# A change to a kernel

A Trainium2 kernel in raw Bass. Each change is traced through the code before it is run; then its result is given, and at the end why.

## The inputs

From the reference program:

~~~python
kernel_name = 'mk_adaln_d1_jaxref_r4_8db7de'
~~~

The reference program's inputs, by name, type and shape:

~~~text
L0_attn_in_features: float32 [8, 512, 256]
L0_attn_q_proj_weight: float32 [256, 256]
L0_attn_k_proj_weight: float32 [256, 256]
L0_attn_v_proj_weight: float32 [256, 256]
L0_attn_o_proj_weight: float32 [256, 256]
L0_ffn_ln_g: float32 [256]
L0_ffn_ln_b: float32 [256]
L0_ffn_wq: float32 [256, 256]
L0_ffn_wk: float32 [256, 256]
L0_ffn_wv: float32 [256, 256]
L0_ffn_wo: float32 [256, 256]
L0_ffn_gate_w: float32 [8, 256]
L0_ffn_w1: float32 [8, 256, 1024]
L0_ffn_b1: float32 [8, 1024]
L0_ffn_w2: float32 [8, 1024, 256]
L0_ffn_b2: float32 [8, 256]
L0_c: float32 [8, 256]
L0_wmod: float32 [256, 1536]
~~~

## The kernel

This version passes the check below. Parts that the changes do not touch are left out, as marked.

~~~python
from contextlib import ExitStack
import numpy as np
# ... lines 3 to 8 stand in the diff
ACT = mybir.ActivationFunctionType
AX_X = mybir.AxisListType.X
P = 128
LN_EPS = 1e-5
GATE_MIN = 0.25
# ... lines 14 to 40 stand in the diff
        if out and part == out[-1][1] + out[-1][2]:
            out[-1][2] += 1
        else:
            out.append([g, part, 1])
    return out
PIECES = {"qk": 2, "v": 2, "attention_out": 2, "ffn_sum": 2, "expert_in": 2, "expert_out": 8}
SLOTS = GROUP
def in_pieces(*item):
    return [(*item, part) for part in range(PIECES[item[0]])]
def attention(main, lead, beside, handed=(), hand_on=None):
    out, waiting = [], {at: [item] for at, item in handed}
    count = max(len(main), len(lead))
    early = set()
    for p in range(count):
        for k in range(SLOTS):
            if p < len(lead) and k not in early:
                out.append(("maxima", *lead[p], k))
            early.discard(k)
            if p < len(main):
                off, a, s = main[p]
                out.append(("scores", off, a, s, k))
            out += waiting.pop((p, k), [])
            for item in beside.pop(p * SLOTS + k, []):
                if item[0] == "maxima_early":
                    if p + 1 < len(lead):
                        early.add(item[1])
                        out.append(("maxima", *lead[p + 1], item[1]))
                elif item[0] == "values_early":
                    early.add("values")
                    out.append(("values", *main[p]))
                else:
                    out.append(item)
        if p < len(main) and "values" in early:
            early.discard("values")
        elif p < len(main):
            waiting.setdefault((p + 1, VALUES_SLOT), []).append(("values", *main[p]))
        if p < len(main):
# ... lines 78 to 84 stand in the diff
        else:
            hand_on += [((p - count, k), (i[0], i[1] - 1, *i[2:])) for i in waiting[p, k]]
    for slot in sorted(beside):
        assert slot >= count * SLOTS
        out += [item for item in beside[slot] if not item[0].endswith("_early")]
    return out
def place(plan, at, items, every=1):
    for n, item in enumerate(items):
        plan.setdefault(at + n * every, []).append(item)
def place_pieces(plan, ats, items):
    for at, item in zip(ats, items, strict=True):
# ... lines 96 to 103 stand in the diff
    for piece, item in enumerate(layernorm_items(off, n)):
        place(plan, at + piece // together, [item])
def features_items(off, n):
    return [("to_features", off, n, c) for c in range(2)]
def v_items(a, off):
# ... lines 109 to 113 left out
def place_experts(plan, off, at):
# ... lines 115 to 117 left out
    for j, start in ((0, at + 12), (1, at + 12 + 4 * SLOTS)):
# ... lines 119 to 127 left out
        if j == 0:
            plan[start + 14].append(("load_expert_out", off, 1))
def sections():
    start = [("load_x", 0), *layernorm_items(0, 0)]
    before = [("load_mod", 0), *features_items(0, 0), ("load_x", 1)]
    for item in v_items(0, 0) + qk_items(0, 0):
# ... lines 134 to 140 stand in the diff
    place(beside, 18, [("stacks", 1, 0)])
    place(beside, 36, [("stacks", 1, 1)])
    for item in v_items(0, 1):
        beside.setdefault(67, []).extend(in_pieces(*item))
    place(beside, 76, [("head_features", 0, 0, 0), ("head_features", 0, 0, 1)])
    place_pieces(beside, (78, 80), out_items(0))
    place(beside, 82, [("load_residual", 1)])
    place_layernorm(beside, 82, 0, 1, 4)
    place(beside, 87, [("ffn_input", 0, 0), ("ffn_input", 0, 1), ("load_mod", 1)])
# ... lines 150 to 152 left out
    place_pieces(beside, (98, 100), v_items(1, 0))
    place_pieces(beside, (103, 106, 109, 112), qk_items(1, 0))
# ... lines 155 to 162 stand in the diff
    place(beside, 2, [("bias_part", 0, 0), ("bias_columns", 0)])
    place(beside, 12, [("head_features", 1, 0, 0), ("head_features", 1, 0, 1)], 2)
# ... lines 165 to 178 left out
    place(beside, 103, [("stacks", 2, 1)])
    place_pieces(beside, (108, 112, 117, 121), qk_items(1, 1))
    place(beside, n1 + 7, [("stacks", 1, 2), ("keep_v", 1)])
# ... lines 182 to 191 stand in the diff
    place(beside, 12, [("head_features", 1, 0, 0), ("head_features", 1, 0, 1)], 2)
    place_pieces(beside, (15, 18), out_items(1))
    place_layernorm(beside, 20, 1, 1, 2)
    place(beside, 29, [("ffn_input", 1, 0), ("ffn_input", 1, 1)])
# ... lines 196 to 201 left out
    for u, at in zip(UNITS[1], (88, 103, 135, 167), strict=True):
        place(beside, at, [("stacks", 1, u)])
    place(beside, n1 + 3, [("keep_v", 1)])
    place_experts(beside, 0, n1 + 12)
# ... lines 206 to 212 stand in the diff
def banks_of(item):
    kind = item[0]
    if kind == "scores":
        return ["scores%d" % (item[4] % 2)]
    if kind == "maxima":
        return ["max%d" % ((GROUP * item[3] + item[4]) % 3)]
    if kind in ("max_rows", "normalise", "head_features", "attention_out"):
# ... lines 220 to 222 left out
    if kind in ("to_features", "qk", "v", "ffn_sum", "expert_out"):
# ... lines 224 to 227 left out
BANKS = ("scores0", "scores1", "max0", "max1", "max2", "out", "misc", "side")
def number_fills(plan):
    begun = dict.fromkeys(BANKS, 0)
    fills, per_loop = {}, {}
    for name, items in plan:
        count = dict.fromkeys(BANKS, 0)
# ... lines 234 to 251 left out
        for bank in BANKS:
            begun[bank] += turns * count[bank]
    return fills, per_loop
def build(nc, x, wq1, wk1, wv1, wo1, ln_g, ln_b, wq2, wk2, wv2, wo2, w1, b1, w2, b2, c, wmod, out):
    _, S, D = x.shape
    E, _, F = w1.shape
    T = S // P
    C = D // P
    FT = F // P
    EXP_TOK = S // 2
# ... lines 262 to 272 stand in the diff
            return ctx.enter_context(nc.sbuf_tensor(name, shape, dt))
        def psum(name, shape):
            return ctx.enter_context(nc.psum_tensor(name, shape, F32))
        def sem(name):
            return ctx.enter_context(nc.semaphore(name))
        region = {b: psum("bank_" + b, [P, 512])[:, :] for b in BANKS}
        outb, misc = region["out"], region["misc"]
# ... lines 280 to 287 stand in the diff
        w_o = [sb("wo%d" % a, [P, C, D]) for a in range(2)]
        w_in = sb("w_in", [P, C, F])
        w_out = sb("w_out", [P, FT, D])
        v_next = sb("v_next", [P, T, HEADS[1], WIDTH[1]])
        x_in = sb("x_in", [P, T, D])
        x_again = sb("x_again", [P, T, D])
        x1 = sb("x1", [P, T, D])
        x_res = sb("x_res", [P, T, D])
        normed = [sb("normed%d" % n, [P, T, D]) for n in range(2)]
        ffn_x = normed[1]
# ... lines 298 to 309 stand in the diff
        heads_T = sb("heads_T", [P, C, S])
        expert_xT = sb("expert_xT", [P, C, S])
        hidden_T = sb("hidden_T", [P, FT, EXP_TOK])
        y_out = sb("y_out", [P, 2, 2, D])
# ... lines 314 to 323 left out
        mean_var = sb("mean_var", [P, 3, T, 2])
        rstd = sb("rstd", [P, 3, T])
# ... lines 326 to 340 stand in the diff
        drained = {b: sem("drained_" + b) for b in BANKS}
        const_made = sem("const_made")
# ... lines 343 to 348 left out
        pro_drained = sem("pro_drained")
        gate_step = sem("gate_step")
        mod_rows_made = sem("mod_rows_made")
# ... lines 352 to 357 stand in the diff
        gate_loaded = sem("gate_loaded")
# ... lines 359 to 363 left out
        moments_made = [sem("moments_made%d" % n) for n in range(3)]
# ... lines 365 to 372 stand in the diff
        max_stored = [[sem("max_stored%d%d" % (a, n)) for n in range(2)] for a in range(2)]
        masked_made = sem("masked_made")
        values_done = [sem("values_done%d" % a) for a in range(2)]
# ... lines 376 to 386 left out
        def number(fill, turn):
            bank, n = fill
            return n if turn is None else turn * per_loop[bank] + n
        def wait(eng, semaphore, value):
            if isinstance(value, int) and value <= 0:
                return
            eng.wait_ge(semaphore, value)
        def wait_apart(eng, semaphore, value):
            wait(eng, semaphore, value)
            if not isinstance(value, int):
                eng.sem_inc(waits_passed, 1)
        def filled_by(name, item):
            return fills[name, item] if (name, item) in fills else fills[name, (*item, 0)]
        def walk(eng, share, in_pieces=False, notes=None, start=False):
            notes = {} if notes is None else notes
            for name, items in plan:
                if (name == "start") != start:
                    continue
                if not in_pieces:
                    items = [i[:-1] if i[0] in PIECES else i for i in items
                             if i[0] not in PIECES or i[-1] == PIECES[i[0]] - 1]
                if name == "loop":
                    noted = dict(notes)
                    with eng.Fori(0, LOOPS) as turn:
                        for item in items:
                            if item[0] in share:
                                share[item[0]](turn + item[1] if item[1] else turn, turn, filled_by(name, item), *item[2:])
                    for key, (bank, n) in notes.items():
                        assert noted.get(key, (bank, n - per_loop[bank])) == (bank, n - per_loop[bank])
                        notes[key] = (bank, n + (LOOPS - 1) * per_loop[bank])
                else:
                    for item in items:
                        if item[0] in share:
                            share[item[0]](item[1] + (LOOPS if name == "after" else 0), None, filled_by(name, item), *item[2:])
        def previous(a, b):
# ... lines 422 to 450 stand in the diff
        def _(sp):
# ... lines 452 to 460 left out
            def load_mod(b, turn, f):
                wait_apart(sp, ffn_x_made, T * b)
                sp.dma_start(mod_bc[:, :, :].rearrange("p v d -> p (v d)"),
                             mod_dram[b, 0:3 * D].partition_broadcast(P)).then_inc(mod_loaded, 16)
            def load_gate(b, turn, f):
                wait_apart(sp, y_made, 2 * b + 1)
                sp.dma_start(gb_bc[:, :], mod_dram[b, 3 * D:4 * D].partition_broadcast(P)).then_inc(gate_loaded, 16)
# ... lines 468 to 472 left out
            def load_expert_in(b, turn, f, j):
# ... lines 474 to 476 left out
                else:
                    bank, _ = hidden_fill[0]
                    wait_apart(sp, filled[bank], number(hidden_fill[0], turn) + 1)
                sp.dma_start(w_in[:, :, :], w1[e].rearrange("(c p) n -> p c n", p=P)).then_inc(w_in_loaded, 16)
            def load_expert_out(b, turn, f, j):
                e = (b * 2 + j) % E
# ... lines 483 to 518 stand in the diff
                sp.dma_start(half, y_out[:, j, :, :]).then_inc(y_stored[j], 16)
            walk(sp, {"load_x": load_x}, start=True)
# ... lines 521 to 527 left out
            sp.dma_start(stage_b1[0:E * FT, :], b1.rearrange("e (f p) -> (e f) p", p=P)).then_inc(weights_in, 16)
            for i, w in enumerate((wq1, wk1, wv1, wo1)):
# ... lines 530 to 542 stand in the diff
            for j in range(2):
                sp.wait_ge(y_stored[j], 16 * BATCHES + 1)
        @block.gpsimd
        def _(pool):
# ... lines 547 to 549 left out
            for a in range(2):
                pool.memset(v_tile[a][:, :, :, WIDTH[a]:WIDTH[a] + 1], 1.0).then_inc(const_made, 1)
            pool.wait_ge(const_made, 5)
            pool.affine_select(out=ident[:, :], in_=ident[:, :], compare_op=ALU.not_equal, fill=1.0, base=0,
# ... lines 554 to 600 stand in the diff
                    return
                bank, _ = f[0]
                wait_apart(pool, drained[bank], number(f[0], turn) + 1)
                q0 = (s % T) * P
# ... lines 605 to 607 left out
            def ffn_input(b, turn, f, half):
# ... lines 609 to 614 left out
            def attention_out(b, turn, f, half):
                (bank, _), = f
                rows = slice(2 * half, 2 * half + 2)
                wait(pool, residual_loaded, 16 * (b + 1))
                wait(pool, drained[bank], number(f[0], turn) + 1)
                pool.tensor_tensor(x1[:, rows, :], x1[:, rows, :], x_again[:, rows, :], ALU.add).then_inc(x1_made, 1)
            def expert_out(b, turn, f, j):
                (bank, _), = f
                wait(pool, res_made, T * (b + 1))
                wait(pool, drained[bank], number(f[0], turn) + 1)
                pool.tensor_tensor(y_out[:, j, :, :], y_out[:, j, :, :], x_res[:, 2 * j:2 * j + 2, :], ALU.add)\
                    .then_inc(y_made, 1)
            def bias_part(b, turn, f, piece):
# ... lines 628 to 631 left out
                for j in range(2):
# ... lines 633 to 639 stand in the diff
            act.wait_ge(small_in, 64)
            nc.scalar.activation(silu[:, 0, :, :], c_T[:, :, :], ACT.Exp, scale=-1.0).then_inc(silu_exp, 1)
# ... lines 642 to 651 stand in the diff
                d = WIDTH[a]
                dst = v_tile[0] if a == 0 else v_next
                nc.scalar.activation(dst[:, 2 * half:2 * half + 2, :, 0:d],
                                     region[bank].rearrange("p (t h d) -> p t h d", t=2, d=d), ACT.Copy)\
                    .then_inc(drained[bank], 1)
            def to_features(b, turn, f, n, cc):
# ... lines 658 to 660 left out
                wait(act, filled[bank], number(f[0], turn) + 1)
                if n == 1:
                    nc.scalar.activation(ffn_xT_next[:, cc, :], region[bank], ACT.Copy).then_inc(drained[bank], 1)
                else:
                    nc.scalar.activation(act_T[:, cc, :], region[bank], ACT.Identity, bias=lnb_T[:, cc:cc + 1],
                                         scale=lng_T[:, cc:cc + 1]).then_inc(drained[bank], 1)
            def scores(b, turn, f, a, s, k):
                q0 = (s % T) * P if CAUSAL[a] else 0
                if k == 0:
                    if s >= 2:
                        wait(act, values_done[a], steps_of[a] * b + s - 1)
                    else:
                        other, count = previous(a, b)
                        wait(act, values_done[other], steps_of[other] * count - 1 + s)
                bank, _ = f[0]
                wait(act, filled[bank], number(f[0], turn) + 1)
                nc.scalar.activation(probs[s % 2][:, k, q0:S], region[bank][:, q0:S], ACT.Exp,
                                     scale=float(WIDTH[a]) ** -0.5).then_inc(drained[bank], 1)
            def values(b, turn, f, a, s):
# ... lines 680 to 684 left out
                groups = [h // GROUP for h in HEADS]
                if g >= 2:
                    wait(act, sums_inverted[a], groups[a] * b + g - 1)
                else:
                    other, count = previous(a, b)
# ... lines 690 to 698 left out
            def gelu(b, turn, f, j, n):
                bank, _ = hidden_fill[n]
# ... lines 701 to 715 left out
            def keep_x(b, turn, f):
                if sum_fill:
                    bank, _ = sum_fill[0]
# ... lines 719 to 724 left out
        def _(pe):
# ... lines 726 to 731 left out
            for i in range(4):
                for ic in range(C):
                    if n >= 2:
                        pe.wait_ge(pro_drained, n - 1)
# ... lines 736 to 740 left out
            pe.wait_ge(pro_drained, n - 1)
            pe.transpose(maxb[0][:, 0:E * FT], stage_b1[0:E * FT, :], ident[0:E * FT, 0:E * FT]).then_inc(pro_filled, 1)
# ... lines 743 to 751 left out
            for k in range(2 * C):
                for cc in range(C):
                    ins = pe.matmul(region["side"][:, k * BATCHES:(k + 1) * BATCHES], stages[0][:, cc, k * P:(k + 1) * P],
                                    silu[:, 0, cc, :], start=(cc == 0), stop=(cc == C - 1))
            ins.then_inc(pro_filled, 1)
# ... lines 757 to 762 stand in the diff
            def to_features(b, turn, f, n, cc):
                (bank, _), = f
                start_fill(f[0], turn)
                if n == 1:
                    wait(pe, ffn_x_made, T * (b + 1))
                    src = ffn_x
                else:
                    wait(pe, normed_made[n], T * (b + 1))
                    src = normed[n % 2]
                for t in range(T):
                    ins = pe.transpose(region[bank][:, t * P:(t + 1) * P], src[:, t, cc * P:(cc + 1) * P], ident[:, :])
                ins.then_inc(filled[bank], 1)
            def wait_drained(fs, turn, into=None):
                for bank, n in {bank: (bank, n) for bank, n in sorted(fs)}.values():
                    if bank != into:
                        wait(pe, drained[bank], number((bank, n), turn) + 1)
# ... lines 779 to 782 left out
            def qk(b, turn, f, a, t, oc, cc):
                (bank, _), = f
                if cc == 0:
                    if t == 0 and oc == 0:
                        wait_drained([features_fill[2 * a, c2] for c2 in range(C)], turn, bank)
                    start_fill(f[0], turn)
                ins = pe.matmul(region[bank], w_qkv[a][t][:, cc, oc * P:(oc + 1) * P], act_T[:, cc, :],
                                start=(cc == 0), stop=(cc == C - 1))
                if cc == C - 1:
                    ins.then_inc(filled[bank], 1)
            def v(b, turn, f, a, half, k):
# ... lines 794 to 799 left out
                for cc in range(C):
                    ins = pe.matmul(region[bank][:, k * D:(k + 1) * D], act_T[:, cc, t * P:(t + 1) * P],
                                    w_qkv[a][2][:, cc, :], start=(cc == 0), stop=(cc == C - 1))
# ... lines 803 to 819 stand in the diff
                start_fill(f[0], turn)
                pe.transpose(misc[0:GROUP * T, 0:P], neg_max[:, g % 2, :], ident[:, :]).then_inc(filled["misc"], 1)
# ... lines 822 to 836 stand in the diff
                g, kt = s // T, s % T
                q0 = kt * P if CAUSAL[a] else 0
                if kt == 0:
# ... lines 840 to 842 left out
                bank, _ = scores_fill[s % 2]
                wait(pe, drained[bank], number(scores_fill[s % 2], turn) + 1)
                if CAUSAL[a]:
                    wait(pe, masked_made, T * HEADS[a] // GROUP * b + s + 1)
# ... lines 847 to 850 left out
                ins.then_inc(values_done[a], 1)
            def normalise(b, turn, f, a, g):
                wait(pe, drained["out"], out_number(b, a, g) + 1)
# ... lines 854 to 856 left out
                ins.then_inc(filled["misc"], 1)
            def out_number(b, a, g):
                first, second = (h // GROUP for h in HEADS)
                other, count = previous(a, b)
# ... lines 861 to 915 left out
            def expert_out(b, turn, f, j, part):
# ... lines 917 to 921 left out
                k, first = part // 4, part % 4 * 2
# ... lines 923 to 932 left out
        def _(dve):
# ... lines 934 to 953 left out
            def layernorm(b, turn, f, n, piece):
                src = (x_in, x1, ffn_x)[n]
                dst = normed[n % 2]
# ... lines 957 to 973 left out
                else:
# ... lines 975 to 977 left out
                    for t in range(2 * half, 2 * half + 2):
                        v.tensor_scalar(dst[:, t, :], src[:, t, :], mean_var[:, n, t, 0:1], rstd[:, n, t:t + 1],
                                        ALU.subtract, ALU.mult).then_inc(normed_made[n], 1)
            def to_features(b, turn, f, n, cc):
# ... lines 982 to 987 left out
                wait(dve, filled[bank], number(f[0], turn) + 1)
                if cc == 0:
                    wait(dve, mod_cur_made, b + 1)
                v.tensor_scalar(act_T[:, cc, :], region[bank], mod_cur[:, C + cc:C + cc + 1], mod_cur[:, cc:cc + 1],
                                ALU.mult, ALU.add).then_inc(drained[bank], 1)
            def qk(b, turn, f, a, t, oc):
# ... lines 994 to 1011 stand in the diff
                                           1.0, -3e38, ALU.add, ALU.max, dst).then_inc(drained[bank], 1)
                else:
                    v.tensor_reduce(dst, region[bank], AX_X, ALU.max).then_inc(drained[bank], 1)
            def max_rows(b, turn, f, a, g):
# ... lines 1016 to 1025 stand in the diff
                groups = HEADS[a] // GROUP
                d = WIDTH[a]
                wait(dve, filled["misc"], number(f[0], turn) + 1)
                turned = misc[:, :].rearrange("p (t k r) -> p t k r", t=T, k=GROUP)
                inv = inv_sum[:, :].rearrange("p (t k) -> p t k", t=T)
                v.reciprocal(inv, turned[:, :, :, d]).then_inc(sums_inverted[a], 1)
                wait(dve, sums_inverted[a], groups * b + g + 1)
                dst = heads[:, :, g * GROUP * d:(g + 1) * GROUP * d].rearrange("p t (k d) -> p t k d", d=d)
                v.tensor_tensor(dst, turned[:, :, :, 0:d], inv.unsqueeze(3).broadcast_to([P, T, GROUP, d]), ALU.mult)\
                    .then_inc(drained["misc"], 1)
            def attention_out(b, turn, f, half):
                (bank, _), = f
                wait(dve, filled[bank], number(f[0], turn) + 1)
# ... lines 1039 to 1041 left out
                rows = slice(2 * half, 2 * half + 2)
                v.tensor_tensor(x1[:, rows, :], region[bank].rearrange("p (t d) -> p t d", t=2),
                                mod_bc[:, 0:1, :].broadcast_to([P, 2, D]), ALU.mult).then_inc(drained[bank], 1)
# ... lines 1045 to 1068 left out
            for i in range(4):
                for ic in range(C):
                    dve.wait_ge(pro_filled, n + 1)
                    src = maxb[n % 2][:, 0:D]
# ... lines 1073 to 1076 left out
                    else:
                        dst = w_qkv[0][2] if i == 2 else w_o[0]
# ... lines 1079 to 1115 left out
def kernel(**inputs):
# ... lines 1117 to 1120 left out
    for name in _INS:
        a = np.ascontiguousarray(inputs[name])
        arrays[f"in_{name}_dram"] = a
        args.append(nc.dram_tensor(f"in_{name}_dram", a.shape, mybir.dt.from_np(a.dtype), kind="ExternalInput").ap())
    for i, (shape, dtype) in enumerate(_OUTS):
        dt = mybir.dt.from_np(np.dtype(dtype))
        args.append(nc.dram_tensor(f"out_{i}_dram", shape, dt, kind="ExternalOutput").ap())
# ... lines 1128 to 1130 left out
~~~

## The check

Each version is built for the chip and then run in the instruction-level simulator with its race detector on. The run must end, and the outputs must be finite and agree with the reference within bounds. A version can fail by a data race, a semaphore race, a deadlock, NaN or inf, wrong values, a read of memory that it has not written, or a refusal by the build. The simulator fills memory that was never written with NaN and refuses most reads of bytes that still belong to an earlier tile.

## Change 1, to the kernel above

~~~diff
--- before.py
+++ after.py
@@ -3,6 +3,7 @@
 import concourse.bass as bass
 from concourse import mybir
 F32 = mybir.dt.float32
+F32R = mybir.dt.float32r
 BF16 = mybir.dt.bfloat16
 I32 = mybir.dt.int32
 ALU = mybir.AluOpType
@@ -14,27 +15,38 @@
 NEWTON = 3
 ROOT_STEPS = 3 + 3 * NEWTON
 MASKED = -1e30
-LEAD = 7
+LEAD = 8
 HEADS = (16, 32)
 WIDTH = (16, 8)
 CAUSAL = (True, False)
-Q_PARTS = ((0, 1, 2, 0, 1, 0), (0, 1, 2, 0, 1, 2, 0, 1, 2))
-K_PARTS = ((0, 0, 0, 1, 1, 2), (0, 1, 2, 1, 2, 0, 2, 0, 1))
-M_PARTS = 3
+Q_PARTS = (0, 1, 0)
+K_PARTS = (0, 0, 1)
+PRODUCTS = 3
+PARTS = 2
+TILES = (2, 4)
+TILE_ROWS = (64, 32)
 UNIT_HEADS = 8
 GROUP = 4
+PIECES_STORED = 8
 BATCHES = 8
 LOOPS = BATCHES - 2
 UNITS = ((0, 1), (2, 3, 4, 5))
-PRODUCT_ROWS = 96
-ZEROED_UNITS = (2, 3, 4)
+STACKS = 5
+STACK_OF = (0, 1, 2, 3, 4, 2)
 T_STEPS = 4
 VALUES_SLOT = 3
 ROWS_SLOT = 1
 NORMALISE_SLOT = 2
 LN_PIECES = 5 + ROOT_STEPS
 def rows_of(a):
-    return WIDTH[a] * len(Q_PARTS[a])
+    return WIDTH[a] * PRODUCTS
+def tile_of(a, k):
+    return k * TILES[a] // GROUP
+def column_of(a, g, k):
+    per = GROUP // TILES[a]
+    return g % (UNIT_HEADS // GROUP) * per + k % per
+def turned(k):
+    return (k + GROUP // 2) % GROUP
 def runs(parts):
     out = []
     for g, part in enumerate(parts):
@@ -78,7 +90,7 @@
             if s % T_STEPS == T_STEPS - 1:
                 waiting.setdefault((p + 3, NORMALISE_SLOT), []).append(("normalise", off, a, s // T_STEPS))
         if p < len(lead) and lead[p][2] % GROUP == GROUP - 1:
-            waiting.setdefault((p + 1, ROWS_SLOT), []).append(("max_rows", lead[p][0], lead[p][1], lead[p][2] // GROUP))
+            waiting.setdefault((p + 2, ROWS_SLOT), []).append(("max_rows", lead[p][0], lead[p][1], lead[p][2] // GROUP))
     for p, k in sorted(waiting):
         if hand_on is None:
             out += waiting[p, k]
@@ -96,8 +108,6 @@
         place(plan, at, in_pieces(*item))
 def steps_of_attention(off, a):
     return [(off, a, s) for s in range(T_STEPS * HEADS[a] // GROUP)]
-def heads_of_attention(off, a):
-    return [(off, a, h) for h in range(HEADS[a])]
 def layernorm_items(off, n):
     return [("layernorm", off, n, piece) for piece in range(LN_PIECES)]
 def place_layernorm(plan, at, off, n, together=1):
@@ -134,7 +144,7 @@
         before += in_pieces(*item)
     before += [("stacks", 0, 0), ("stacks", 0, 1), *layernorm_items(1, 0), *features_items(1, 0),
                ("load_residual", 0), ("load_gate", 0)]
-    ahead = heads_of_attention(0, 0) + heads_of_attention(1, 0)
+    ahead = steps_of_attention(0, 0) + steps_of_attention(1, 0)
     before += attention([], ahead[:LEAD], {})
     beside = {}
     place_pieces(beside, (1, 5, 9, 13), qk_items(0, 1))
@@ -155,8 +165,8 @@
     place(beside, 114, [("stacks", 0, 2), ("stacks", 0, 3), ("keep_v", 0), ("keep_x", 0)])
     first = []
     before += attention(steps_of_attention(0, 0) + steps_of_attention(1, 0), ahead[LEAD:], beside, hand_on=first)
-    first = [(at, (i[0], i[1] + 1, *i[2:])) for at, i in first]
-    before += attention([], heads_of_attention(0, 1)[:LEAD], {})
+    before += attention([], steps_of_attention(0, 1)[:LEAD], {}, hand_on=first)
+    first = sorted((at, (i[0], i[1] + 1, *i[2:])) for at, i in first)
     n1 = SLOTS * T_STEPS * HEADS[1] // GROUP
     beside = {}
     place(beside, 0, [("load_x", 2), ("load_expert_in", 0, 0), ("load_expert_out", 0, 0), ("stacks", 0, 4)])
@@ -182,10 +192,10 @@
     place(beside, n1 + 35, [("stacks", 1, 3)])
     place_experts(beside, 0, n1 + 12)
     place(beside, n1 + 64, [("load_gate", 1)])
-    ahead = heads_of_attention(0, 1)[LEAD:] + heads_of_attention(2, 0) + heads_of_attention(1, 1)[:LEAD]
+    ahead = steps_of_attention(0, 1)[LEAD:] + steps_of_attention(2, 0) + steps_of_attention(1, 1)[:LEAD]
     left = []
     loop = attention(steps_of_attention(0, 1) + steps_of_attention(2, 0), ahead, beside, first, left)
-    assert first == left
+    assert first == sorted(left)
     beside = {}
     place(beside, 0, [("stacks", 0, 4), ("load_expert_in", 0, 0), ("load_expert_out", 0, 0)])
     place(beside, 2, [("bias_part", 0, 0), ("bias_columns", 0)])
@@ -206,7 +216,7 @@
     place(beside, n1 + 48, [("load_gate", 1), ("load_expert_in", 1, 0), ("load_expert_out", 1, 0)])
     place(beside, n1 + 56, [("bias_part", 1, 0), ("bias_columns", 1)])
     place_experts(beside, 1, 2 * n1)
-    ahead = heads_of_attention(0, 1)[LEAD:] + heads_of_attention(1, 1)
+    ahead = steps_of_attention(0, 1)[LEAD:] + steps_of_attention(1, 1)
     after = attention(steps_of_attention(0, 1) + steps_of_attention(1, 1), ahead, beside, first)
     after = [item for item in after if item != ("keep_x", 2)]
     return (("start", start), ("before", before), ("loop", loop), ("after", after))
@@ -262,11 +272,10 @@
     assert S == 512 and D == 256 and T == 4 and C == 2 and EXP_TOK == 256
     plan = sections()
     fills, per_loop = number_fills(plan)
-    q_dram = [nc.dram_tensor("q_parts0", (2, 3, D, S), BF16, kind="Internal").ap(),
-              nc.dram_tensor("q_parts1", (2, C, 3, P, S), BF16, kind="Internal").ap()]
-    k_dram = [nc.dram_tensor("k_parts0", (2, 3, D, S), BF16, kind="Internal").ap(),
-              nc.dram_tensor("k_parts1", (2, C, 3, P, S), BF16, kind="Internal").ap()]
-    zero_dram = nc.dram_tensor("zero_rows", (PRODUCT_ROWS - rows_of(1), UNIT_HEADS * S), BF16, kind="Internal").ap()
+    q_dram = [nc.dram_tensor("q_parts0", (2, PRODUCTS, D, S), F32, kind="Internal").ap(),
+              nc.dram_tensor("q_parts1", (2, C, PRODUCTS, P, S), F32, kind="Internal").ap()]
+    k_dram = [nc.dram_tensor("k_parts0", (2, PRODUCTS, D, S), F32, kind="Internal").ap(),
+              nc.dram_tensor("k_parts1", (2, C, PRODUCTS, P, S), F32, kind="Internal").ap()]
     mod_dram = nc.dram_tensor("mod_rows", (BATCHES, 4 * D), F32, kind="Internal").ap()
     with ExitStack() as ctx:
         def sb(name, shape, dt=F32):
@@ -280,8 +289,11 @@
         ident = sb("ident", [P, P])
         causal = sb("causal", [P, S])
         zeros = sb("zeros", [P, P], BF16)
-        q_stack = [sb("q_stack%d" % n, [P, UNIT_HEADS, S], BF16) for n in range(3)]
-        k_stack = [sb("k_stack%d" % n, [P, UNIT_HEADS, S], BF16) for n in range(3)]
+        columns = [UNIT_HEADS // TILES[0 if n in UNITS[0] else 1] for n in range(STACKS)]
+        q_stacks = [sb("q_stack%d" % n, [P, columns[n], S], F32R) for n in range(STACKS)]
+        k_stacks = [sb("k_stack%d" % n, [P, columns[n], S], F32R) for n in range(STACKS)]
+        q_stack = [q_stacks[n] for n in STACK_OF]
+        k_stack = [k_stacks[n] for n in STACK_OF]
         probs = [sb("probs%d" % n, [P, GROUP, S]) for n in range(2)]
         v_tile = [sb("v_tile%d" % a, [P, T, HEADS[a], WIDTH[a] + 1]) for a in range(2)]
         w_qkv = [[sb("w%s%d" % (n, a), [P, C, D]) for n in "qkv"] for a in range(2)]
@@ -298,12 +310,10 @@
         ffn_xT_next = sb("ffn_xT_next", [P, C, S])
         ffn_xT = sb("ffn_xT", [P, C, S])
         act_T = sb("act_T", [P, C, S])
-        parts = [sb("parts%s" % n, [P, 3, C, S], BF16) for n in "qk"]
-        rest = sb("rest", [P, 2, S])
+        parts = sb("parts", [P, PARTS, C, S], F32R)
         neg_max = sb("neg_max", [P, 2, GROUP * T])
         max_row = sb("max_row", [GROUP * T, 2, P])
-        max_rest = sb("max_rest", [GROUP * T, 2, P])
-        max_parts = sb("max_parts", [GROUP * T, 2, M_PARTS, P], BF16)
+        max_parts = sb("max_parts", [GROUP * T, 2, PARTS, P], F32R)
         out_raw = sb("out_raw", [P, 2, S])
         inv_sum = sb("inv_sum", [P, T * GROUP])
         heads = sb("heads", [P, T, D])
@@ -326,15 +336,16 @@
         root = sb("root", [P, 3, 2, T])
         c_T = sb("c_T", [P, C, BATCHES])
         silu = sb("silu", [P, 3, C, BATCHES])
+        ones = y_out[0:max(TILES), 0:1, :, :].rearrange("p j t d -> p j (t d)")
         mod_row = hidden_T[0:BATCHES, 0:4, :]
         gate_tmp = hidden_T[0:BATCHES, 4:8, :].rearrange("b (k i) d -> b k i d", k=2)
         def stage(tile, at, shape):
             n = shape[0] * shape[1]
-            flat_tile = tile[:, :, :].rearrange("p a s -> p (a s)")[:, 2 * at:2 * (at + n)].bitcast(F32)
+            flat_tile = tile[:, :, :].rearrange("p a s -> p (a s)")[:, at:at + n]
             return flat_tile.rearrange("p (c d) -> p c d", c=shape[0])
-        stage_w = [stage(q_stack[i % 3], C * D * (i // 3), (C, D)) for i in range(4)]
-        stage_w2 = [stage(q_stack[i], C * D, (C, D)) for i in (1, 2)]
-        stage_b1 = stage(q_stack[0], 2 * C * D, (1, P))[:, 0, :]
+        stage_w = [stage(w_in, C * D * i, (C, D)) for i in range(4)]
+        stage_w2 = [stage(w_out, C * D * i, (C, D)) for i in range(2)]
+        stage_b1 = stage(w_out, 2 * C * D, (1, P))[:, 0, :]
         stage_mod = probs[0][:, :, :].rearrange("p a s -> p (a s)")[:, 0:C * 768].rearrange("p (c n) -> p c n", c=C)
         stage_mod2 = probs[1][:, :, :].rearrange("p a s -> p (a s)")[:, 0:C * 768].rearrange("p (c n) -> p c n", c=C)
         filled = {b: sem("filled_" + b) for b in BANKS}
@@ -352,6 +363,7 @@
         mod_stored = sem("mod_stored")
         perm_done = sem("perm_done")
         ones_made = sem("ones_made")
+        ones_in = sem("ones_in")
         waits_passed = sem("waits_passed")
         x_loaded = sem("x_loaded")
         mod_loaded = sem("mod_loaded")
@@ -365,8 +377,6 @@
         rstd_made = [sem("rstd_made%d" % n) for n in range(3)]
         normed_made = [sem("normed_made%d" % n) for n in range(3)]
         top_made = [sem("top_made%d" % a) for a in range(2)]
-        second_made = [sem("second_made%d" % a) for a in range(2)]
-        split_made = [sem("split_made%d" % a) for a in range(2)]
         parts_stored = [sem("parts_stored%d" % a) for a in range(2)]
         stack_loaded = [sem("stack_loaded%d" % u) for u in range(6)]
         max_split = [sem("max_split%d" % a) for a in range(2)]
@@ -422,29 +432,17 @@
             if a == 0:
                 return (1, b - 1) if not isinstance(b, int) or b > 1 else (0, b)
             return (0, b + 2) if not isinstance(b, int) or b + 2 <= BATCHES else (1, b)
-        def buffer_of(u, b):
-            if isinstance(b, int) and (b == 0 and u < 2 or b == BATCHES - 1 and u >= 2):
-                return (u + 1) % 3
-            return u % 3
-        def buffer_free(u, b):
+        def stack_free(u, b):
             per = 2 * T
-            one, all_one = values_done[1], steps_of[1]
-            if u < 2:
-                if isinstance(b, int) and b < 2:
-                    return values_done[0], per * b * u
-                return one, all_one * (b - 2) + per * (u + 2)
-            if isinstance(b, int) and b == BATCHES - 1:
-                return one, all_one * (b - 1) + per * u if u < 5 else all_one * b + per
-            if u == 2:
-                return (values_done[0], 2 * per) if isinstance(b, int) and b == 0 else (one, all_one * b)
-            if u == 5:
-                return one, all_one * b + per
-            return values_done[0], 2 * per * (b + 1) + per * (u - 2)
+            if u in UNITS[0]:
+                return values_done[0], steps_of[0] * b - per * (1 - u)
+            if u == UNITS[1][-1]:
+                return values_done[1], steps_of[1] * b + per
+            if isinstance(b, int):
+                return values_done[1], steps_of[1] * b - (0 if u == UNITS[1][0] else per * (5 - u))
+            return values_done[0], steps_of[0] * (b + 1) + 1
         def unit_of(a, h):
             return UNITS[a][h // UNIT_HEADS]
-        stack_dmas = [len(runs(Q_PARTS[a])) + len(runs(K_PARTS[a])) for a in (0, 0, 1, 1, 1, 1)]
-        for u in ZEROED_UNITS:
-            stack_dmas[u] += 1
         steps_of = [T * h // GROUP for h in HEADS]
         block = ctx.enter_context(nc.Block())
         @block.sync
@@ -483,36 +481,38 @@
                 wait_apart(sp, y_made, 2 * b + j + 1)
                 sp.dma_start(w_out[:, :, :], w2[e].rearrange("(f p) n -> p f n", p=P)).then_inc(w_out_loaded, 16)
             def qk(b, turn, f, a, t, oc):
-                n = 2 * t + oc
-                wait_apart(sp, split_made[a], 4 * b + n + 1)
+                bank, _ = f[0]
+                wait_apart(sp, drained[bank], number(f[0], turn) + 1)
                 dram = (q_dram, k_dram)[t][a][b % 2]
                 dst = dram[:, oc * P:(oc + 1) * P, :] if a == 0 else dram[oc]
-                sp.dma_start(dst.rearrange("i p s -> p i s"), parts[t][:, :, oc, :]).then_inc(parts_stored[a], 16)
+                dst = dst.rearrange("i p s -> p i s")
+                src = parts[:, :, oc, :].bitcast(F32)
+                for g, part, n in runs((Q_PARTS, K_PARTS)[t]):
+                    sp.dma_start(dst[:, g:g + n, :], src[:, part:part + n, :]).then_inc(parts_stored[a], 16)
             def stacks(b, turn, f, u):
                 a = 0 if u in UNITS[0] else 1
                 d = WIDTH[a]
-                buf = buffer_of(u, b)
-                wait_apart(sp, parts_stored[a], 16 * 4 * (b + 1))
-                wait_apart(sp, *buffer_free(u, b))
-                at = u % 2 * UNIT_HEADS * S
-                for dram, stack, order in ((q_dram, q_stack, Q_PARTS[a]), (k_dram, k_stack, K_PARTS[a])):
+                wait_apart(sp, parts_stored[a], 16 * PIECES_STORED * (b + 1))
+                wait_apart(sp, *stack_free(u, b))
+                at = u % 2 * UNIT_HEADS
+                per, rows = GROUP // TILES[a], rows_of(a)
+                for dram, stack in ((q_dram, q_stack), (k_dram, k_stack)):
                     src = dram[0][b % 2] if a == 0 else dram[1][b % 2, (u - 2) // 2]
-                    src = src.rearrange("i (d h) s -> (i d) (h s)", d=d)[:, at:at + UNIT_HEADS * S]
-                    dst = stack[buf][:, :, :].rearrange("p h s -> p (h s)")
-                    for g, part, n in runs(order):
-                        sp.dma_start(dst[g * d:(g + n) * d, :], src[part * d:(part + n) * d, :])\
-                          .then_inc(stack_loaded[u], 16)
-                if u in ZEROED_UNITS:
-                    sp.dma_start(k_stack[buf][rows_of(1):PRODUCT_ROWS, :, :].rearrange("p h s -> p (h s)"), zero_dram[:, :])\
-                      .then_inc(stack_loaded[u], 16)
+                    src = src.rearrange("i (d h) s -> (i d) h s", d=d)[:, at:at + UNIT_HEADS, :]
+                    src = src.rearrange("r (g t k) s -> t r g (k s)", t=TILES[a], k=per)
+                    for t in range(TILES[a]):
+                        dst = stack[u][t * TILE_ROWS[a]:t * TILE_ROWS[a] + rows, :, :].bitcast(F32)
+                        sp.dma_start(dst.rearrange("r (g k) s -> r g (k s)", k=per), src[t]).then_inc(stack_loaded[u], 16)
             def max_rows(b, turn, f, a, g):
                 groups = HEADS[a] // GROUP
                 u = unit_of(a, g * GROUP)
-                r, h = P - M_PARTS, g * GROUP % UNIT_HEADS
-                wait_apart(sp, max_split[a], 4 * groups * b + 4 * g + 4)
-                for m in range(M_PARTS):
-                    dst = q_stack[buffer_of(u, b)][r + m:r + m + 1, h:h + GROUP, :].rearrange("p h (q t) -> p (h q) t", t=P)
-                    sp.dma_start(dst, max_parts[:, g % 2, m, :]).then_inc(max_stored[a][g % 2], 16)
+                wait_apart(sp, max_split[a], 2 * groups * b + 2 * g + 2)
+                per = GROUP // TILES[a]
+                at = column_of(a, g, 0)
+                for m in range(PARTS):
+                    dst = q_stack[u][rows_of(a) + m:P:TILE_ROWS[a], at:at + per, :].bitcast(F32)
+                    sp.dma_start(dst.rearrange("t k (q c) -> t (k q) c", c=P), max_parts[:, g % 2, m, :].bitcast(F32))\
+                      .then_inc(max_stored[a][g % 2], 16)
             def expert_out(b, turn, f, j):
                 wait_apart(sp, y_made, 2 * b + j + 2)
                 half = out[b].rearrange("(j t p) d -> j p t d", j=2, p=P)[j]
@@ -530,13 +530,17 @@
                 sp.dma_start(stage_w[i], w.rearrange("(c p) n -> p c n", p=P)).then_inc(weights_in, 16)
             for w, st in ((wq2, stage_w2[0]), (wk2, stage_w2[1]), (wv2, w_qkv[1][2][:, :, :]), (wo2, w_o[1][:, :, :])):
                 sp.dma_start(st, w.rearrange("(c p) n -> p c n", p=P)).then_inc(weights_in, 16)
-            sp.wait_ge(ones_made, 4)
-            sp.dma_start(zero_dram[:, :], k_stack[0][0:PRODUCT_ROWS - rows_of(1), :, :].rearrange("p h s -> p (h s)"))\
-              .then_inc(mod_stored, 16)
+            sp.wait_ge(ones_made, 1)
+            for n in range(STACKS):
+                a = 0 if n in UNITS[0] else 1
+                for m in range(PARTS):
+                    row = k_stacks[n][rows_of(a) + m:P:TILE_ROWS[a], :, :].bitcast(F32)
+                    sp.dma_start(row, ones[0:TILES[a]].broadcast_to([TILES[a], columns[n], S])).then_inc(ones_in, 16)
             sp.wait_ge(mod_rows_made, 6)
             sp.dma_start(mod_dram[:, :], mod_row[:, :, :].rearrange("b v d -> b (v d)")).then_inc(mod_stored, 16)
-            sp.wait_ge(mod_stored, 32)
-            sp.wait_ge(ones_made, 9)
+            sp.wait_ge(mod_stored, 16)
+            sp.wait_ge(pro_drained, 9)
+            sp.wait_ge(perm_done, 4)
             walk(sp, {"load_x": load_x, "load_residual": load_residual, "load_mod": load_mod, "load_gate": load_gate,
                       "load_expert_in": load_expert_in, "load_expert_out": load_expert_out, "qk": qk,
                       "stacks": stacks, "max_rows": max_rows, "expert_in": expert_in, "expert_out": expert_out})
@@ -554,47 +558,21 @@
                                pattern=[[-1, P]], channel_multiplier=1).then_inc(const_made, 1)
             pool.affine_select(out=causal[:, S - P:S], in_=causal[:, S - P:S], compare_op=ALU.is_ge, fill=MASKED,
                                base=0, pattern=[[-1, P]], channel_multiplier=1).then_inc(const_made, 1)
-            pool.memset(k_stack[0][:, :, :], 1.0).then_inc(ones_made, 1)
-            for n in range(1, 3):
-                pool.memset(k_stack[n][:, :, :], 1.0).then_inc(ones_made, 1)
-            pool.wait_ge(ones_made, 3)
-            for n in range(3):
-                pool.memset(k_stack[n][0:P - M_PARTS, :, :], 0.0).then_inc(ones_made, 1)
-            pool.wait_ge(pro_drained, 9)
-            pool.wait_ge(perm_done, 4)
-            for n in range(3):
-                pool.memset(q_stack[n][:, :, :], 0.0).then_inc(ones_made, 1)
-            def qk(b, turn, f, a, t, oc):
-                n = 4 * b + 2 * t + oc
-                buf = (2 * t + oc) % 2
-                bank, _ = f[0]
-                wait_apart(pool, drained[bank], number(f[0], turn) + 1)
-                if t == 0 and oc == 0:
-                    other, count = previous(a, b)
-                    wait_apart(pool, parts_stored[other], 64 * count)
-                pool.tensor_copy(parts[t][:, 1, oc, :], rest[:, buf, :]).then_inc(second_made[a], 1)
-                wait(pool, second_made[a], n + 1)
-                pool.tensor_tensor(parts[t][:, 2, oc, :], rest[:, buf, :], parts[t][:, 1, oc, :], ALU.subtract)\
-                    .then_inc(split_made[a], 1)
+            pool.memset(ones, 1.0).then_inc(ones_made, 1)
             def max_rows(b, turn, f, a, g):
                 groups = HEADS[a] // GROUP
-                n = 4 * groups * b + 4 * g
+                n = 2 * groups * b + 2 * g
                 buf = g % 2
                 wait(pool, drained["misc"], number(f[0], turn) + 1)
-                per = [48 * (h // GROUP // 2) for h in HEADS]
+                per = [16 * PARTS * (h // GROUP // 2) for h in HEADS]
                 if g >= 2:
-                    wait_apart(pool, max_stored[a][buf], per[a] * b + 48 * (g // 2))
+                    wait_apart(pool, max_stored[a][buf], per[a] * b + 16 * PARTS * (g // 2))
                 else:
                     other, count = previous(a, b)
                     wait_apart(pool, max_stored[other][buf], per[other] * count)
                 pool.tensor_copy(max_parts[:, buf, 0, :], max_row[:, buf, :]).then_inc(max_split[a], 1)
                 wait(pool, max_split[a], n + 1)
-                pool.tensor_tensor(max_rest[:, buf, :], max_row[:, buf, :], max_parts[:, buf, 0, :], ALU.subtract)\
-                    .then_inc(max_split[a], 1)
-                wait_apart(pool, max_split[a], n + 2)
-                pool.tensor_copy(max_parts[:, buf, 1, :], max_rest[:, buf, :]).then_inc(max_split[a], 1)
-                wait(pool, max_split[a], n + 3)
-                pool.tensor_tensor(max_parts[:, buf, 2, :], max_rest[:, buf, :], max_parts[:, buf, 1, :],
+                pool.tensor_tensor(max_parts[:, buf, 1, :], max_row[:, buf, :], max_parts[:, buf, 0, :].bitcast(F32),
                                    ALU.subtract).then_inc(max_split[a], 1)
             def scores(b, turn, f, a, s, k):
                 if not CAUSAL[a] or k < GROUP - 1:
@@ -633,7 +611,7 @@
                     wait(pool, bias_gated, 2 * b + j + 1)
                     for t in range(2 * j, 2 * j + 2):
                         pool.tensor_tensor(x_res[:, t, :], x1[:, t, :], b2_bc[:, j, :], ALU.add).then_inc(res_made, 1)
-            walk(pool, {"qk": qk, "max_rows": max_rows, "scores": scores, "ffn_input": ffn_input, "bias_part": bias_part,
+            walk(pool, {"max_rows": max_rows, "scores": scores, "ffn_input": ffn_input, "bias_part": bias_part,
                         "attention_out": attention_out, "expert_out": expert_out})
         @block.scalar
         def _(act):
@@ -642,10 +620,12 @@
             def qk(b, turn, f, a, t, oc):
                 (bank, n), = f
                 wait(act, filled[bank], number(f[0], turn) + 1)
-                if t == 0 and oc == 0:
+                if oc == 0 and t == 0:
                     other, count = previous(a, b)
-                    wait(act, parts_stored[other], 64 * count)
-                nc.scalar.activation(parts[t][:, 0, oc, :], region[bank], ACT.Copy).then_inc(top_made[a], 1)
+                    wait(act, parts_stored[other], 16 * PIECES_STORED * count)
+                elif oc == 0:
+                    wait(act, parts_stored[a], 16 * PIECES_STORED * b + 16 * PIECES_STORED // 2)
+                nc.scalar.activation(parts[:, 0, oc, :], region[bank], ACT.Copy).then_inc(top_made[a], 1)
             def v(b, turn, f, a, half):
                 (bank, n), = f
                 wait(act, filled[bank], number(f[0], turn) + 1)
@@ -757,6 +737,7 @@
             pe.wait_ge(pro_drained, 9)
             pe.wait_ge(mod_rows_made, 6)
             pe.wait_ge(perm_done, 4)
+            pe.wait_ge(ones_in, 16 * PARTS * STACKS)
             def start_fill(f, turn):
                 bank, _ = f
                 wait(pe, drained[bank], number(f, turn))
@@ -803,17 +784,20 @@
                 if k == 1:
                     ins.then_inc(filled[bank], 1)
             maxima_fill = {}
-            def maxima(b, turn, f, a, h, qt):
-                u = unit_of(a, h)
-                buf, hh, r = buffer_of(u, b), h % UNIT_HEADS, P - M_PARTS
-                if hh == 0 and qt == 0:
-                    wait(pe, stack_loaded[u], 16 * stack_dmas[u] * (b + 1))
+            def maxima(b, turn, f, a, s, k):
+                g, qt = s // T, s % T
+                u = unit_of(a, g * GROUP)
+                if g * GROUP % UNIT_HEADS == 0 and qt == 0 and k == 0:
+                    wait(pe, stack_loaded[u], 16 * 2 * TILES[a] * (b + 1))
                 bank, _ = f[0]
                 keys = (qt + 1) * P if CAUSAL[a] else S
                 start_fill(f[0], turn)
-                pe.matmul(region[bank][:, 0:keys], q_stack[buf][0:r, hh, qt * P:(qt + 1) * P],
-                          k_stack[buf][0:r, hh, 0:keys], start=True, stop=True).then_inc(filled[bank], 1)
-                maxima_fill[h // GROUP] = f[0]
+                kk = turned(k)
+                first, at = tile_of(a, kk) * TILE_ROWS[a], column_of(a, g, kk)
+                rows = slice(first, first + rows_of(a))
+                pe.matmul(region[bank][:, 0:keys], q_stack[u][rows, at, qt * P:(qt + 1) * P],
+                          k_stack[u][rows, at, 0:keys], start=True, stop=True).then_inc(filled[bank], 1)
+                maxima_fill[g] = f[0]
             def max_rows(b, turn, f, a, g):
                 bank, _ = maxima_fill[g]
                 wait(pe, drained[bank], number(maxima_fill[g], turn) + 1)
@@ -822,15 +806,15 @@
             def scores(b, turn, f, a, s, k):
                 g, kt = s // T, s % T
                 u = unit_of(a, g * GROUP)
-                buf = buffer_of(u, b)
                 q0 = kt * P if CAUSAL[a] else 0
                 if kt == 0 and k == 0:
                     groups = HEADS[a] // GROUP
-                    wait(pe, max_stored[a][g % 2], 48 * (groups // 2) * b + 48 * (g // 2 + 1))
+                    wait(pe, max_stored[a][g % 2], 16 * PARTS * (groups // 2) * b + 16 * PARTS * (g // 2 + 1))
                 bank, _ = f[0]
                 start_fill(f[0], turn)
-                h = (g * GROUP + k) % UNIT_HEADS
-                pe.matmul(region[bank][:, q0:S], k_stack[buf][:, h, kt * P:(kt + 1) * P], q_stack[buf][:, h, q0:S],
+                first, at = tile_of(a, k) * TILE_ROWS[a], column_of(a, g, k)
+                rows = slice(first, first + rows_of(a) + PARTS)
+                pe.matmul(region[bank][:, q0:S], k_stack[u][rows, at, kt * P:(kt + 1) * P], q_stack[u][rows, at, q0:S],
                           start=True, stop=True).then_inc(filled[bank], 1)
                 scores_fill[s % 2] = f[0]
             def values(b, turn, f, a, s):
@@ -994,18 +978,14 @@
                 (bank, _), = f
                 n = 2 * t + oc
                 wait(dve, top_made[a], 4 * b + n + 1)
-                if n >= 2:
-                    wait(dve, split_made[a], 4 * b + n - 1)
-                else:
-                    other, count = previous(a, b)
-                    wait(dve, split_made[other], 4 * count)
-                v.tensor_tensor(rest[:, n % 2, :], region[bank], parts[t][:, 0, oc, :], ALU.subtract)\
+                v.tensor_tensor(parts[:, 1, oc, :], region[bank], parts[:, 0, oc, :].bitcast(F32), ALU.subtract)\
                     .then_inc(drained[bank], 1)
-            def maxima(b, turn, f, a, h, qt):
-                g = h // GROUP
+            def maxima(b, turn, f, a, s, k):
+                g, qt = s // T, s % T
                 bank, _ = f[0]
                 (wait_apart if CAUSAL[a] else wait)(dve, filled[bank], number(f[0], turn) + 1)
-                dst = neg_max[:, g % 2, h % GROUP * T + qt:h % GROUP * T + qt + 1]
+                at = turned(k) * T + qt
+                dst = neg_max[:, g % 2, at:at + 1]
                 if CAUSAL[a]:
                     keys = (qt + 1) * P
                     v.tensor_tensor_reduce(region[bank][:, 0:keys], region[bank][:, 0:keys], causal[:, S - keys:S],
@@ -1016,10 +996,10 @@
                 wait(dve, filled["misc"], number(f[0], turn) + 1)
                 groups = [h // GROUP for h in HEADS]
                 if g >= 2:
-                    wait(dve, max_split[a], 4 * groups[a] * b + 4 * (g - 1))
+                    wait(dve, max_split[a], 2 * groups[a] * b + 2 * (g - 1))
                 else:
                     other, count = previous(a, b)
-                    wait(dve, max_split[other], 4 * groups[other] * count)
+                    wait(dve, max_split[other], 2 * groups[other] * count)
                 v.tensor_scalar(max_row[:, g % 2, :], misc[0:GROUP * T, 0:P], -1.0, None, ALU.mult)\
                     .then_inc(drained["misc"], 1)
             def normalise(b, turn, f, a, g):
~~~

### Trace

1. Hunks in order.
   - F32R is added. LEAD goes from 7 to 8. Q_PARTS and K_PARTS become three products of two parts. TILES, TILE_ROWS and STACKS appear, with STACK_OF (0,1,2,3,4,2), `tile_of`, `column_of` and `turned`.
   - `attention`: "max_rows" moves from p+1 to p+2.
   - `sections`: lead lists are now steps rather than heads, and the last call in "before" now hands on to `first` too.
   - DRAM parts become F32 and `zero_dram` goes.
   - Stacks: three BF16 buffers become five F32R ones. `parts` is shared by q and k, and `rest` and `max_rest` go.
   - Staging moves to `w_in` and `w_out`. `ones` aliases `y_out`, and `ones_in` is new.
   - `second_made` and `split_made` go.
   - `buffer_free` becomes `stack_free`.
   - SP `qk`, `stacks` and `max_rows`, the prologue stores, Pool, ACT, PE and DVE are rewritten to match.

2. Hand-on lists: does `assert first == sorted(left)` hold? First call: main 16+16 = 32 steps, lead 24. Left over are values at (32,3) and normalise at (34,2), giving (0,3) and (2,2). Second call: lead 8, s=7 gives max_rows at (9,1), so (1,1). Loop: 48 main and 24+16+8 = 48 lead. p=47 gives (48,3), (50,2) and (49,1), that is (0,3), (2,2) and (1,1). Batch offsets are lowered by 1 and `first` is raised by 1, so they agree.

3. Head layout. a=0: `per` = 2, head k sits in tile k//2, column g%2*2 + k%2. The load's "r (g t k) s -> t r g (k s)" puts h = 4g+2t+k in tile t, column 2g+k. a=1: tile k, column g%2. Both match. Rows 48+2 fit in 64 and 24+2 in 32. Max rows: source partition k*T+q, destination order t, k, q; 2*8*128 = 16*128 elements.

4. `parts` reuse. runs((0,1,0)) gives [0,0,2],[2,0,1]; runs((0,0,1)) gives [0,0,1],[1,0,2]. That is two DMAs per piece and 8 per batch, equal to PIECES_STORED. ACT at t=1, oc=0 waits for 128*b + 64, the four q stores; the k stores cannot be issued before their own drains. DVE follows `top_made`. Closed by `wait(act, parts_stored[a], 16 * PIECES_STORED * b + 16 * PIECES_STORED // 2)`.

5. Ones rows: 5*2 DMAs of 16 give 160, and PE waits `16 * PARTS * STACKS` = 160. The partition step (64 or 32) is in dim 0, and the source `y_out` is written by Pool with `ones_made`. The F32 bitcasts on both sides keep these DMAs from casting; the Trainium skill's page "DMA: Bandwidth & Descriptors" ties casts to GpSimd. Row tiles start at 0/64 or 0/32/64/96, which its page "TensorE: Matmul & The Clock Gate" names as tile positions. Two scores from different row tiles in one bank are separated by `start_fill`.

6. `stack_free`, attention 1. u=5 waits for 32b+8, unit 2 done. u=2, 3 and 4 with integer b wait for 32b, 32b-16 and 32b-8. In the loop they wait for `values_done[0]` at 16(b+1)+1, the first values of attention 0 after attention 1 of batch b-1. Each covers the earlier readers of its stack.

7. `stack_free`, attention 0: `return values_done[0], steps_of[0] * b - per * (1 - u)`, with steps_of[0] = 16 and per = 8. For b=0 the values are -8 and 0, so there is no wait. For b=1, u=0 it is 8; for b=1, u=1 it is 16. The old code asked 0 and 8 there, because batch 1 went to other buffers. The placements did not move: `place(beside, 18, [("stacks", 1, 0)])` and `place(beside, 36, [("stacks", 1, 1)])`. Can value 8 arrive before PE needs the stack?

8. PE's order in the first main call of "before". The lead is `ahead[LEAD:]`, so at p=0 it is attention 0, batch 0, s=8. At p=8 it is index 16, batch 1, s=0. Slot (8,0) emits ("maxima",1,0,0,0) first. In that function g=0, qt=0, k=0, so PE waits `stack_loaded[0]` at 16*2*2*(1+1) = 128. Batch 0 supplied 64; the rest is the SP load of batch 1, which waits for `values_done[0]` >= 8. The eighth increment comes from values s=7. Its p is 7, and `waiting.setdefault((p + 1, VALUES_SLOT), ...)` puts it at (8,3), after the maxima at (8,0). PE's instruction stream is in order, so PE stands at a wait whose release lies further down its own stream.

9. Could a "values_early" item in lines 150 to 152, left out, issue values s=7 at p=7? The printed neighbours there sit at slots 87 and 98, while p=7 is slots 28 to 31. Even so, unit 1 is caught. SP reaches ("stacks",1,1) at slot 36 and waits for 16, which needs values s=15. Behind it on SP is max_rows g=3: lead s=11+4=15 at p=7, so (9,1), slot 37. PE's scores s=12 at (12,0) wait `max_stored[0][1]` at 32*(3//2+1) = 64, which needs that max_rows store. Scores s=12 precede values s=15, so this is a second cycle.

10. The same blocking for g=2: SP stands at ("stacks",1,0), slot 18, while max_rows g=2 is at (5,1), slot 21. Scores s=8 at (8,0) need it at 64, and values s=7 come after them. All the counts are integers in "before", so no timing removes the cycle.

11. Remaining places. Pool's `max_split` counts go from 4 to 2 per group in Pool, DVE and SP alike. `max_stored` is 32 per group, matching `16 * PARTS`. SP's prologue now waits `pro_drained` 9 and `perm_done` 4 itself, before its second walk.

12. Ranking: the layout, counts and operand types traced hold on the printed lines. The fault is that attention 0's stacks for batch 1 now wait for batch 0's values to finish, with the loads left at their old places. It is met in the "before" section at step 8 and is certain on every schedule. Forecast: the kernel will stop with PE and SP waiting on each other.

Verdict before the run: it deadlocks (chance of passing: 4 in 100).

### Result

The version deadlocked.

~~~text
DeadlockException: Deadlock detected!
simulate(): machine quiescent with 23 timeline(s) still parked — deadlock:
  core 0 I-137: parked on SemWait { wait: SyncWait { sync_type: semaphore, id: 167, ant_name: Some("values_done0"), wait_mode: sem_ge_imm, wait_value: Some(8), wait_reg: None }, receive_overhead_ns: 0 }
  core 0 I-1481: parked on SemWait { wait: SyncWait { sync_type: semaphore, id: 100, ant_name: Some("filled_scores0"), wait_mode: sem_ge_imm, wait_value: Some(17), wait_reg: None }, receive_overhead_ns: 8 }
[cut]
~~~

## Trying a fix

Steps 7 to 10 found this fault. The message shows `values_done0` awaited at 8, the count step 7 derives for ("stacks", 1, 0); its waiter is I-137, likely SP. I-1481, likely ACT, only starves on `filled_scores0` at 17. The message is cut. A repair must put the freeing values before both loads. The same slip recurs for batch 7.

~~~diff
--- before.py
+++ after.py
@@ -34,4 +34,5 @@
 STACKS = 5
 STACK_OF = (0, 1, 2, 3, 4, 2)
+LAST_STACK_OF = (0, 1, 3, 4, 2, 3)
 T_STEPS = 4
 VALUES_SLOT = 3
@@ -149,6 +150,6 @@
     beside = {}
     place_pieces(beside, (1, 5, 9, 13), qk_items(0, 1))
-    place(beside, 18, [("stacks", 1, 0)])
-    place(beside, 36, [("stacks", 1, 1)])
+    place(beside, 31, [("values_early",), ("stacks", 1, 0)])
+    place(beside, 63, [("values_early",), ("stacks", 1, 1)])
     for item in v_items(0, 1):
         beside.setdefault(67, []).extend(in_pieces(*item))
@@ -293,6 +294,7 @@
         q_stacks = [sb("q_stack%d" % n, [P, columns[n], S], F32R) for n in range(STACKS)]
         k_stacks = [sb("k_stack%d" % n, [P, columns[n], S], F32R) for n in range(STACKS)]
-        q_stack = [q_stacks[n] for n in STACK_OF]
-        k_stack = [k_stacks[n] for n in STACK_OF]
+        def stack_at(u, b):
+            return (LAST_STACK_OF if isinstance(b, int) and b == BATCHES - 1 else STACK_OF)[u]
+        q_stack, k_stack = q_stacks, k_stacks
         probs = [sb("probs%d" % n, [P, GROUP, S]) for n in range(2)]
         v_tile = [sb("v_tile%d" % a, [P, T, HEADS[a], WIDTH[a] + 1]) for a in range(2)]
@@ -437,4 +439,6 @@
             if u in UNITS[0]:
                 return values_done[0], steps_of[0] * b - per * (1 - u)
+            if isinstance(b, int) and b == BATCHES - 1:
+                return values_done[1], steps_of[1] * b - per * (4 - u)
             if u == UNITS[1][-1]:
                 return values_done[1], steps_of[1] * b + per
@@ -502,5 +506,5 @@
                     src = src.rearrange("r (g t k) s -> t r g (k s)", t=TILES[a], k=per)
                     for t in range(TILES[a]):
-                        dst = stack[u][t * TILE_ROWS[a]:t * TILE_ROWS[a] + rows, :, :].bitcast(F32)
+                        dst = stack[stack_at(u, b)][t * TILE_ROWS[a]:t * TILE_ROWS[a] + rows, :, :].bitcast(F32)
                         sp.dma_start(dst.rearrange("r (g k) s -> r g (k s)", k=per), src[t]).then_inc(stack_loaded[u], 16)
             def max_rows(b, turn, f, a, g):
@@ -511,5 +515,5 @@
                 at = column_of(a, g, 0)
                 for m in range(PARTS):
-                    dst = q_stack[u][rows_of(a) + m:P:TILE_ROWS[a], at:at + per, :].bitcast(F32)
+                    dst = q_stack[stack_at(u, b)][rows_of(a) + m:P:TILE_ROWS[a], at:at + per, :].bitcast(F32)
                     sp.dma_start(dst.rearrange("t k (q c) -> t (k q) c", c=P), max_parts[:, g % 2, m, :].bitcast(F32))\
                       .then_inc(max_stored[a][g % 2], 16)
@@ -796,6 +800,7 @@
                 first, at = tile_of(a, kk) * TILE_ROWS[a], column_of(a, g, kk)
                 rows = slice(first, first + rows_of(a))
-                pe.matmul(region[bank][:, 0:keys], q_stack[u][rows, at, qt * P:(qt + 1) * P],
-                          k_stack[u][rows, at, 0:keys], start=True, stop=True).then_inc(filled[bank], 1)
+                n = stack_at(u, b)
+                pe.matmul(region[bank][:, 0:keys], q_stack[n][rows, at, qt * P:(qt + 1) * P],
+                          k_stack[n][rows, at, 0:keys], start=True, stop=True).then_inc(filled[bank], 1)
                 maxima_fill[g] = f[0]
             def max_rows(b, turn, f, a, g):
@@ -815,5 +820,6 @@
                 first, at = tile_of(a, k) * TILE_ROWS[a], column_of(a, g, k)
                 rows = slice(first, first + rows_of(a) + PARTS)
-                pe.matmul(region[bank][:, q0:S], k_stack[u][rows, at, kt * P:(kt + 1) * P], q_stack[u][rows, at, q0:S],
+                n = stack_at(u, b)
+                pe.matmul(region[bank][:, q0:S], k_stack[n][rows, at, kt * P:(kt + 1) * P], q_stack[n][rows, at, q0:S],
                           start=True, stop=True).then_inc(filled[bank], 1)
                 scores_fill[s % 2] = f[0]
~~~

Values s=7 and s=15 now precede their dependent loads, and each load precedes the lead maxima at slots 32 and 64. Batch 7's unit 2 load at slot 88 would have waited for values at slot 131; the rotated stacks ask for values at 67, 99, 131 and 163, each before its load at 88, 103, 135 and 167. Left-out placements, especially unit 5 in the loop, and untested F32R accuracy remain risks, but the printed order favours a pass. Chance of passing: 77 in 100.

The patched version passed the check.

The run confirms that the patched version ends with outputs in bounds; it was not run on a chip. The patch cures the fault and keeps the five F32R stacks. In PE's stream, values s=7 now stand before scores s=8, and values s=15 before scores s=0 of batch 1; both stood after them. The sentence that a repair must put the freeing values before both loads is too strict: the releasing instruction may have a later slot in another stream if neither it nor anything it needs is queued behind the load, or behind an instruction that waits for the load. The batch 7 rotation was never tested alone, so its need is argued, not proven. The forecast left unit 5's left-out loop placement open.

## Why change 1 failed

The rule: a wait inside an in-order stream can end only if what raises its count needs nothing queued behind that wait or behind a wait that depends on it. It comes from the code, in-order streams and integer counts, and the runs bear it out.

In the kernel before the change, unit 0 of batch 1 had a buffer that attention 0 of batch 0 did not use. Unit 1 took that of batch 0's unit 0, and its load at slot 36 stood after the values at slot 35. A chip would hang too (not run): the Trainium skill's page "Debugging Trainium Hangs" lists unsatisfiable semaphore waits.

The trace in hindsight. Steps 7 and 8 decided it, with the exact wait of 8. Step 5 slips in one detail: the ones DMAs bitcast only their destination, since their source, a view of `y_out`, is F32 already; that they do not cast still holds. Step 9's doubt about "values_early" rested on lines left out; the parked wait of 8 shows that values s=7 had not run. The cycles of steps 9 and 10 are gone in the patched version: slot 31 follows max_rows g=2 (21), and slot 63 follows g=3 (37).

Step 6 tested only coverage and missed a further cycle in "after" (not run alone): `("stacks", 1, 2)` at slot 88 waits for 32*7 = 224, while max_rows g=7, slot 101, is behind it on SP and scores s=28 need it. `LAST_STACK_OF` with 224 - 8*2 = 208 removes that: values s=15 stand at slot 67.

To carry over. When buffers are re-mapped so that a load waits for later readers, recompute each placed load's wait value, find the instruction that releases it, and check that neither that instruction nor anything it needs is queued behind the load in its stream, or behind an instruction that waits for the load. The releasing instruction may have a later slot in another stream if this holds.
